# Mass-below-cut evaluation of the first diffusion step on VectorE, rewritten as a clamped sum and a count

A Trainium2 kernel in raw Bass, reviewed for correctness before it was run.

## The reference

~~~python
import numpy as np
import jax
import jax.numpy as jnp
def _softmax(x, axis=-1):
    return jax.nn.softmax(x, axis=axis)
def _gelu(x):
    return jax.nn.gelu(x, approximate=True)
def _silu(x):
    return jax.nn.silu(x)
def _sigmoid(x):
    return jax.nn.sigmoid(x)
def _layernorm(x, axis=-1, eps=1e-05):
    m = jnp.mean(x, axis=axis, keepdims=True)
    v = jnp.var(x, axis=axis, keepdims=True)
    return (x - m) / jnp.sqrt(v + eps)
def _scatter_add(tgt, idx, src, axis=0):
    return tgt.at[idx].add(src)
def _segment_sum(src, seg, n):
    return jax.ops.segment_sum(src, seg, n)
kernel_name = 'mk_adj_preln_d2_adj_r2_905e27'
def setup_inputs(seed: int=0):
    np.random.seed(seed)
    _w = jnp.asarray
    def _rec_inputs():
        import jax
        import jax.numpy as jnp
        _gk = jax.random.key(seed)
        x = -0.0002928 + 1 * jax.random.normal(jax.random.fold_in(_gk, 1), (3327, 256), jnp.float32)
        _w = (1.0 + jnp.arange(3327, dtype=jnp.float32)) ** (-0.5)
        _w = _w / _w.mean()
        _pij = jnp.clip(0.00240457 * _w[:, None] * _w[None, :], 0.0, 1.0)
        _a = jax.random.uniform(jax.random.fold_in(_gk, 2), (3327, 3327)) < _pij
        _a = jnp.logical_or(_a, jnp.eye(3327, dtype=bool))
        _af = _a.astype(jnp.float32)
        adj = _af
        return (x, adj)
    x, adj = _rec_inputs()
    def _L0_gnn_setup():
        import jax, jax.numpy as jnp
        import numpy as np
        N = 4096
        F_IN = 256
        F_OUT = 256
        DENSITY = 0.01
        key = jax.random.key(seed)
        k_x, k_adj, k_w, k_b = jax.random.split(key, 4)
        input_features = jax.random.normal(k_x, (N, F_IN), dtype=jnp.float32)
        adj = (jax.random.uniform(k_adj, (N, N)) < DENSITY).astype(jnp.float32)
        idx = jnp.arange(N)
        adj = adj.at[idx, idx].set(1.0)
        W = jax.random.normal(k_w, (F_IN, F_OUT), dtype=jnp.float32) / np.sqrt(F_IN)
        b = jax.random.normal(k_b, (F_OUT,), dtype=jnp.float32) * 0.01
        return {'input_features': input_features, 'adj': adj, 'W': W, 'b': b}
    _L0_gnn_all = _L0_gnn_setup()
    _L0_gnn_in = {k: v for k, v in _L0_gnn_all.items() if k in ('W', 'b')}
    del _L0_gnn_all
    def _L1_gnn_setup():
        import jax, jax.numpy as jnp
        import numpy as np
        N, D_IN, D_ATTN, STEPS, P_NUC, TAU = (2048, 256, 64, 2, 0.9, 1.0)
        LN_EPS = 1e-05
        def _xavier(key, shape):
            fan_in, fan_out = (shape[-2], shape[-1])
            lim = np.sqrt(6.0 / (fan_in + fan_out))
            return jax.random.uniform(key, shape, jnp.float32, -lim, lim)
        def _adj_from_feats(Xa, W1, W2, W3):
            Q = Xa @ W1
            K = Xa @ W3
            logits = Q @ W2 @ K.T / TAU
            idx = jnp.argsort(-logits, axis=1)
            vals = jnp.take_along_axis(logits, idx, axis=1)
            csum = jnp.cumsum(jax.nn.softmax(vals, axis=1), axis=1)
            k_i = jnp.sum(csum < P_NUC, axis=1) + 1
            ranks = jnp.arange(logits.shape[1])[None, :]
            keep_sorted = ranks < k_i[:, None]
            inv = jnp.argsort(idx, axis=1)
            keep = jnp.take_along_axis(keep_sorted, inv, axis=1)
            masked = jnp.where(keep, logits, -jnp.inf)
            return jax.nn.softmax(masked, axis=1)
        key = jax.random.key(seed)
        ks = jax.random.split(key, 9)
        return {'X': jax.random.normal(ks[0], (N, D_IN), jnp.float32), 'S': jax.random.uniform(ks[1], (N, N), jnp.float32), 'W1': _xavier(ks[2], (D_IN, D_ATTN)), 'W2': _xavier(ks[3], (D_ATTN, D_ATTN)), 'W3': _xavier(ks[4], (D_IN, D_ATTN)), 'U1': _xavier(ks[5], (STEPS, D_IN, D_IN)), 'U2': _xavier(ks[6], (STEPS, D_IN, D_IN)), 'U3': _xavier(ks[7], (STEPS, D_IN, D_IN)), 'gamma': jnp.ones((D_IN,), jnp.float32), 'beta': jnp.zeros((D_IN,), jnp.float32)}
    _L1_gnn_all = _L1_gnn_setup()
    _L1_gnn_in = {k: v for k, v in _L1_gnn_all.items() if k in ('W1', 'W2', 'W3', 'U1', 'U2', 'U3', 'gamma', 'beta')}
    del _L1_gnn_all
    return {'x': x, 'adj': adj, 'L0_gnn_W': _L0_gnn_in['W'], 'L0_gnn_b': _L0_gnn_in['b'], 'L1_gnn_W1': _L1_gnn_in['W1'], 'L1_gnn_W2': _L1_gnn_in['W2'], 'L1_gnn_W3': _L1_gnn_in['W3'], 'L1_gnn_U1': _L1_gnn_in['U1'], 'L1_gnn_U2': _L1_gnn_in['U2'], 'L1_gnn_U3': _L1_gnn_in['U3'], 'L1_gnn_gamma': _L1_gnn_in['gamma'], 'L1_gnn_beta': _L1_gnn_in['beta']}
def reference(x, adj, L0_gnn_W, L0_gnn_b, L1_gnn_W1, L1_gnn_W2, L1_gnn_W3, L1_gnn_U1, L1_gnn_U2, L1_gnn_U3, L1_gnn_gamma, L1_gnn_beta):
    import jax
    import jax.numpy as jnp
    def _L0_gnn_ref(input_features, adj, W, b):
        import jax, jax.numpy as jnp
        import numpy as np
        N = 4096
        F_IN = 256
        F_OUT = 256
        DENSITY = 0.01
        A = (adj != 0).astype(input_features.dtype)
        hidden = input_features @ W + b
        deg = jnp.sum(A, axis=0)
        return A @ hidden / deg[:, None]
    def _L1_gnn_ref(X, S, W1, W2, W3, U1, U2, U3, gamma, beta):
        import jax, jax.numpy as jnp
        import numpy as np
        N, D_IN, D_ATTN, STEPS, P_NUC, TAU = (2048, 256, 64, 2, 0.9, 1.0)
        LN_EPS = 1e-05
        def _xavier(key, shape):
            fan_in, fan_out = (shape[-2], shape[-1])
            lim = np.sqrt(6.0 / (fan_in + fan_out))
            return jax.random.uniform(key, shape, jnp.float32, -lim, lim)
        def _adj_from_feats(Xa, W1, W2, W3):
            Q = Xa @ W1
            K = Xa @ W3
            logits = Q @ W2 @ K.T / TAU
            idx = jnp.argsort(-logits, axis=1)
            vals = jnp.take_along_axis(logits, idx, axis=1)
            csum = jnp.cumsum(jax.nn.softmax(vals, axis=1), axis=1)
            k_i = jnp.sum(csum < P_NUC, axis=1) + 1
            ranks = jnp.arange(logits.shape[1])[None, :]
            keep_sorted = ranks < k_i[:, None]
            inv = jnp.argsort(idx, axis=1)
            keep = jnp.take_along_axis(keep_sorted, inv, axis=1)
            masked = jnp.where(keep, logits, -jnp.inf)
            return jax.nn.softmax(masked, axis=1)
        n = X.shape[0]
        S = S + jnp.eye(n, dtype=X.dtype)
        Rf = S / jnp.clip(S.sum(axis=1, keepdims=True), 1e-12)
        Rb = S / jnp.clip(S.sum(axis=0), 1e-12)[:, None]
        Xf, Xb, Xa = (X, X, X)
        Z = jnp.zeros_like(X)
        for s in range(STEPS):
            A = _adj_from_feats(Xa, W1, W2, W3)
            Xf = Rf @ Xf
            Xb = Rb @ Xb
            Xa = A @ Xa
            Z = Z + (Xf @ U1[s] + Xb @ U2[s] + Xa @ U3[s])
        Y = X + Z
        mu = Y.mean(axis=-1, keepdims=True)
        var = Y.var(axis=-1, keepdims=True)
        return (Y - mu) / jnp.sqrt(var + LN_EPS) * gamma + beta
    h = jnp.maximum(_layernorm(x, axis=-1), 0.0)
    x = x + _L0_gnn_ref(h, adj, L0_gnn_W, L0_gnn_b)
    h = jnp.maximum(_layernorm(x, axis=-1), 0.0)
    x = x + _L1_gnn_ref(h, adj, L1_gnn_W1, L1_gnn_W2, L1_gnn_W3, L1_gnn_U1, L1_gnn_U2, L1_gnn_U3, L1_gnn_gamma, L1_gnn_beta)
    return x
_drawn_inputs = setup_inputs
def setup_inputs(seed=0):
    import zlib
    import numpy as np
    out = dict(_drawn_inputs(seed))
    spreads = {'L1_gnn_gamma': (1.0, 0.2), 'L1_gnn_beta': (0.0, 0.1)}
    factors = {'L0_gnn_b': 4.81}
    for name, (base, spread) in spreads.items():
        noise = np.random.default_rng([zlib.crc32(name.encode()), seed]).standard_normal(out[name].shape)
        drawn = base * np.exp(spread * noise) if base else spread * noise
        out[name] = jnp.asarray(drawn.astype(out[name].dtype))
    for name, factor in factors.items():
        out[name] = (out[name] * factor).astype(out[name].dtype)
    return out
~~~

## The kernel before

This version passed the check below.

Parts that the change does not touch are left out, as marked.

~~~python
import concourse.bass as bass
from concourse import mybir
from contextlib import ExitStack
FP32 = mybir.dt.float32
BF16 = mybir.dt.bfloat16
FP16 = mybir.dt.float16
I32 = mybir.dt.int32
ALU = mybir.AluOpType
ACT = mybir.ActivationFunctionType
AX = mybir.AxisListType
P = 128
N = 3327
D = 256
DA = 64
DC = D // P
NT = (N + P - 1) // P
NP = NT * P
TAIL = N - (NT - 1) * P
EPS = 1e-5
NUCLEUS = 0.9
DMA = 16
BITS = float(1 << 23)
FIRST_T = (0.67657238, 1.78427799)
FIRST_MEAN = (-0.63995741, -0.94682075)
FIRST = (24.118, -122.116)
MEAN_LEAST = -30.0
UNDER_LEAST = 0x3A831000
EVALS = (2, 3)
EVALS_SCALAR = (0, 1)
LATE_AT = (2, 2)
AIM = (9.1, 7.7)
POWER = 1.62
SCALAR_POWER = 1.032
SCALAR_AIM = 0.03
SETTLED = 19.2
CEILING = 1.0001
CLIMB = (1.01, 1.02, 1.05, 1.3, 3.0)
WAYS = 10
WAY = -(-N // WAYS)
PICKS = 24
TAKE = 3.0e38
MARGIN = 10.0
TRIES = 4.0
OVER = 1.000001
HALVES = ((0, NT // 2), (NT // 2, NT))
CHUNK = 1024
LOGIT_CHUNKS = [(c, min(CHUNK, NP - c)) for c in range(0, NP, CHUNK)]
NL = len(LOGIT_CHUNKS)
LOGITS_EARLY = list(range(min(2, NL)))
LOGITS_LATE = list(range(min(2, NL), NL))
FLIP_ADJ = 8
ADJ_GROUPS = [(k, min(FLIP_ADJ, NT - k)) for k in range(0, NT, FLIP_ADJ)]
NA = len(ADJ_GROUPS)
FLIP_P = 4
P_GROUPS = [(k, min(FLIP_P, NT - k)) for k in range(0, NT, FLIP_P)]
NG = len(P_GROUPS)
def graph_layers(nc, x, adj, w0, b0, w1, w2, w3, u1, u2, u3, gamma, beta, out):
    ctx = ExitStack()
    with ctx:
        def sb(name, shape, dt=FP32):
            return ctx.enter_context(nc.sbuf_tensor(name, shape, dt))
        def sem(name):
            return ctx.enter_context(nc.semaphore(name))
        s_dram = nc.dram_tensor("s_scratch", [NT, P, NP], BF16, kind="Internal").ap()
        x1_dram = nc.dram_tensor("x1_scratch", [P, NT * D], FP32, kind="Internal").ap()
        xa_dram = nc.dram_tensor("xa_scratch", [NT, P, D], FP32, kind="Internal").ap()
        q_dram = nc.dram_tensor("q_scratch", [2, NT, DA, P], FP32, kind="Internal").ap()
        y_dram = nc.dram_tensor("y_scratch", [NT, P, D], FP32, kind="Internal").ap()
# ... lines 69 to 79 left out
        scraps = sb("scraps", [P, NP], mybir.dt.uint8)
        terms = scraps[:, 0:N]
        flags_row = scraps[0:1, 0:4 * P].bitcast(FP32)
        probs_t = sb("probs_t", [P, NP])
# ... lines 84 to 138 left out
        point = mine[:, 0:2]
        cut = mine[:, 0:1]
        my_total = mine[:, 2:3]
        my_target = mine[:, 3:4]
# ... lines 143 to 150 left out
        goal = cells[:, 0:1]
        under = sb("under", [P, 1])
        settled = sb("settled", [P, 1], I32)
        ceiling = sb("ceiling", [P, 1])
# ... lines 155 to 166 left out
        junk = spare[:, WAYS * 8 + 2 * PICKS:WAYS * 8 + 3 * PICKS]
        taken_sum = cells[:, 2:3]
        tied = cells[:, 3:4]
        crowded = cells[:, 4:5]
# ... lines 171 to 187 left out
        bank = [ctx.enter_context(nc.psum_tensor(f"bank{i}", [P, 512], FP32)) for i in range(4)]
        lg = [ctx.enter_context(nc.psum_tensor(f"lg{i}", [P, CHUNK], FP32)) for i in range(2)]
# ... lines 190 to 278 left out
        V, A, G, T = nc.vector, nc.scalar, nc.gpsimd, nc.tensor
# ... lines 280 to 287 left out
        def tile3(buf, t):
            return buf[:, t, :] if isinstance(t, int) else buf[:, bass.ds(t, 1), :].rearrange("p a d -> p (a d)")
        def tile4(buf, t, part):
            if isinstance(t, int):
                return buf[:, t, part, :]
            return buf[:, bass.ds(t, 1), part:part + 1, :].rearrange("p a q d -> p (a q d)")
        def dram_tile(buf, t):
            return buf[t] if isinstance(t, int) else buf[bass.ds(t, 1)].rearrange("a p n -> (a p) n")
        def flat(ap):
            return ap.rearrange("p a b -> p (a b)")
# ... lines 298 to 362 left out
        def _(pool):
# ... lines 364 to 385 left out
            def load_adj(t, m, b):
                pool.wait_ge(adj_flipped, (t - 1) * NA + 8)
                pool.wait_ge(x_in, DMA * 2)
                if is_last(t):
                    G.memset(natural[b][:, :], 0.0)
                    pool.drain()
                    pool.dma_start(natural[b][0:TAIL, 0:N], adj[(NT - 1) * P:N, :]).then_inc(nat_in[b], DMA)
                else:
                    pool.dma_start(natural[b][:, 0:N], adj[bass.ds(t * P, P), :]).then_inc(nat_in[b], DMA)
            tiles_loop(pool, load_adj)
            pool.wait_ge(x1_stored, DMA)
            def low_parts(t, m, b):
                pool.wait_ge(fb_ready[0], t + 2)
                G.tensor_tensor(tile4(both, t, 1), xfb[:, :], tile4(both, t, 0), ALU.subtract).then_inc(lo_ready[0], 1)
            tiles_loop(pool, low_parts)
        @block.scalar
        def _(act):
# ... lines 403 to 444 left out
            for s in range(2):
                act.drain()
                r0, r1 = DA * s, DA * (s + 1)
                def exponentials(t, b):
                    act.wait_ge(logits_copied[s], t + 1)
                    A.activation(expo[b][:, 0:N], expo[b][:, 0:N], ACT.Exp, bias=neg_max[b],
                                 accum_out=total[b])
                    act.drain()
                    A.activation(first[:, :], total[b].bitcast(I32), ACT.Copy, scale=FIRST_T[s], bias=FIRST[s] * BITS)
# ... lines 454 to 458 left out
                    if EVALS_SCALAR[s] == 0:
                        last.then_inc(expo_ready[s], 1)
                    else:
                        A.activation(bias[:, :], slack[b].bitcast(I32), ACT.Copy, scale=SCALAR_POWER,
                                     bias=SCALAR_POWER * (SCALAR_AIM * BITS - 256.0 * BITS))
                        act.drain()
                def refine(b, r):
                    if r >= EVALS_SCALAR[s]:
                        return
                    A.activation(unused, expo[b][:, 0:N], ACT.Sign, scale=-1.0, bias=first_cut[b], accum_out=signs[:, :])
                    act.drain()
                    A.activation(unused, expo[b][:, 0:N], ACT.Relu, scale=-1.0, bias=first_cut[b], accum_out=lack[:, :])
                    A.activation(neg_count[:, :], signs[:, :], ACT.Copy, scale=-0.5, bias=-N / 2.0 - 0.25)
                    act.drain()
# ... lines 473 to 477 left out
                    if r == EVALS_SCALAR[s] - 1:
                        last.then_inc(expo_ready[s], 1)
                    else:
                        act.drain()
                def diffused(t):
# ... lines 483 to 486 left out
                    A.activation(xfb[:, 0:D], s_ps[:, 0:D], ACT.Copy, scale=row_inv[:, bass.ds(t, 1)])
                    last = A.activation(xfb[:, D:2 * D], s_ps[:, 0:D] if s == 0 else s_ps[:, D:2 * D], ACT.Copy,
                                        scale=col_inv[:, bass.ds(t, 1)])
                    if s == 0:
# ... lines 491 to 493 left out
                def step(t, m, b):
# ... lines 495 to 520 left out
                    if s == 0:
# ... lines 522 to 524 left out
                        act.dma_start(dram_tile(y_dram, t), y_tile[:, :]).then_inc(y_stored[0], DMA)
                    else:
                        A.activation(tile3(y_all, t), pv_ps[:, 0:D], ACT.Copy).then_inc(y_out[1], 1)
                for t in range(2):
# ... lines 529 to 536 left out
        def _(pe):
# ... lines 538 to 552 left out
            def convolve(t, m, b, first=False):
# ... lines 554 to 559 left out
                for g, (k0, n) in enumerate(ADJ_GROUPS):
                    pe.wait_ge(adj_moved_s if g % 2 else adj_moved_v, t * (NA // 2) + g // 2 + 1)
                    view = flip_ps[g % 2][:, :].bitcast(BF16)
                    for k in range(n):
# ... lines 564 to 606 left out
            for s in range(2):
                r0, r1 = DA * s, DA * (s + 1)
                def logits(t, b, uses, chunks):
                    pe.wait_ge(q_in[s][b], DMA * uses)
                    for c in chunks:
                        c0, w = LOGIT_CHUNKS[c]
                        pe.wait_ge(logits_used[s], t * NL + c + 1)
                        for c1 in range(0, w, 512):
                            n = min(512, w - c1)
                            last = T.matmul(lg[c % 2][:, c1:c1 + n], q_tile[b][r0:r1, :], k_t[r0:r1, c0 + c1:c0 + c1 + n],
                                            start=True, stop=True)
                        last.then_inc(logits_ready[s], 1)
                def diffuse(t, b, uses):
                    pe.wait_ge(s_in[s][b], DMA * uses)
                    pe.wait_ge(fb_ready[s], t + 1)
                    width, src = (D, parts) if s == 0 else (2 * D, both)
                    for k in range(NT):
                        for part in range(2):
# ... lines 625 to 627 left out
                def step(t, m, b):
# ... lines 629 to 652 left out
                        diffuse(t + 1, 1 - b, m + 1 + b)
                    pe.wait_ge(xa_ready[s], t + 3)
                    for c in range(DC):
                        last = T.transpose(pv_ps[:, D + c * P:D + (c + 1) * P], ht[b][:, c * P:(c + 1) * P], ident[:, :])
                    last.then_inc(x_turned[s], 1)
                    pe.wait_ge(x_t_ready[s], t + 1)
                    if s == 0:
                        query_key(t, 1, qk_step[0], qk_out[0])
                    if s == 0:
                        T.matmul(pv_ps[:, 0:D], ident[:, :], tile3(xcur, t), start=True, stop=False)
                    else:
                        pe.wait_ge(y_loaded[1], DMA * (t + 1))
                        T.matmul(pv_ps[:, 0:D], ident[:, :], y_in[:, :], start=True, stop=False)
                    for j, turned_part in enumerate((xfbt[:, 0:DC, :], xfbt[:, DC:2 * DC, :], xt[:, :, :])):
                        for c in range(DC):
                            last = T.matmul(pv_ps[:, 0:D], turned_part[:, c, :], u_sb[:, j, c, :], start=False,
                                            stop=(j == 2 and c == DC - 1))
                    last.then_inc(y_done[s], 1)
                    if s == 0:
                        pe.wait_ge(qk_out[0], (t + 1) * 2 + 2)
                if s == 1:
                    pe.wait_ge(xa_in, DMA)
                    pe.wait_ge(lo_ready[0], NT + 1)
                pe.wait_ge(u_in[s], DMA * 3)
                pe.wait_ge(k_mean, s + 1)
                for t in range(2):
                    logits(t, t, 1, LOGITS_EARLY + LOGITS_LATE)
                diffuse(0, 0, 1)
                tiles_loop(pe, step)
        @block.vector
        def _(dve):
            for slots, count in free_slots:
                dve.sem_inc(slots, count)
            V.memset(xcur[:, NT - 1, :], 0.0).then_inc(x_pad, 1)
            dve.wait_ge(x_in, DMA * 2)
            def norm_stats(src):
                dve.drain()
                tiles_loop(dve, lambda t, m, b: V.bn_stats(tile3(stats, t), tile3(src, t)))
                dve.drain()
                V.tensor_tensor(mean[:, :], stats[:, :, 1], stats[:, :, 4], ALU.add)
                V.tensor_tensor(rstd[:, :], stats[:, :, 1], stats[:, :, 4], ALU.subtract)
                V.tensor_tensor(var[:, :], stats[:, :, 2], stats[:, :, 5], ALU.add)
                dve.drain()
                V.tensor_scalar(mean[:, :], mean[:, :], 0.5, None, ALU.mult)
                V.tensor_tensor(rstd[:, :], rstd[:, :], rstd[:, :], ALU.mult)
                V.tensor_scalar(var[:, :], var[:, :], 1.0 / D, EPS, ALU.mult, ALU.add)
                dve.drain()
                V.scalar_tensor_tensor(out=var[:, :], in0=rstd[:, :], scalar=0.25, in1=var[:, :], op0=ALU.mult,
                                       op1=ALU.add)
                dve.drain()
            def over_features(numbers, t0, t1):
                return numbers[:, t0:t1].rearrange("p (t a) -> p t a", a=1).broadcast_to([P, t1 - t0, D])
            def over_tiles(row, n):
                return row.rearrange("p (a d) -> p a d", a=1).broadcast_to([P, n, D])
            def stds(n):
                dve.nop().then_inc(var_ready, 1)
                dve.wait_ge(std_ready, n)
                V.reciprocal(rstd[:, :], rstd[:, :])
                dve.drain()
            def normalised(dst, src, t):
                V.tensor_scalar(dst, src, mean[:, bass.ds(t, 1)], rstd[:, bass.ds(t, 1)], ALU.subtract, ALU.mult)
                dve.drain()
            def rectified_parts(t, h):
                V.tensor_scalar(h, h, 0.0, None, ALU.max)
                dve.drain()
                V.tensor_copy(tile4(parts, t, 0), h)
                dve.drain()
                V.tensor_tensor(tile4(parts, t, 1), h, tile4(parts, t, 0), ALU.subtract)
                dve.drain()
            norm_stats(xcur)
            stds(1)
            for half, (t0, t1) in enumerate(HALVES):
                h = x1_all[:, t0:t1, :]
                V.tensor_tensor(h, xcur[:, t0:t1, :], over_features(mean, t0, t1), ALU.subtract)
                dve.drain()
                V.scalar_tensor_tensor(out=h, in0=h, scalar=0.0, in1=over_features(rstd, t0, t1), op0=ALU.max,
                                            op1=ALU.mult).then_inc(h_made, 1)
            dve.drain()
            for half, (t0, t1) in enumerate(HALVES):
                dve.wait_ge(high_made, half + 1)
                V.tensor_tensor(parts[:, t0:t1, 1, :], x1_all[:, t0:t1, :], parts[:, t0:t1, 0, :], ALU.subtract)
            dve.drain()
            dve.nop().then_inc(h_ready, 1)
            dve.wait_ge(consts_ready, 1)
            dve.wait_ge(weights_in, DMA * 7)
            def convolve(t, m, b):
                dve.wait_ge(s_stored[b], DMA * (m + 1))
                for g, (k0, n) in enumerate(ADJ_GROUPS):
                    if g % 2 == 0:
                        dve.wait_ge(adj_flipped, t * NA + g + 9)
                        V.tensor_copy(flat(s_tile[b][:, k0:k0 + n, :]), flip_ps[0][:, :].bitcast(BF16)[:, 0:n * P]).then_inc(adj_moved_v, 1)
                dve.wait_ge(conv_done, t + 1)
                V.tensor_tensor(tile3(s_tile[b], t), tile3(s_tile[b], t), ident_bf[:, :], ALU.add).then_inc(s_made, 1)
                dve.wait_ge(proj_done, t + 1)
                V.scalar_tensor_tensor(out=tile3(x1_all, t), in0=b0_sb[:, :], scalar=row_n[:, bass.ds(t, 1)],
                                            in1=pv_ps[:, D:2 * D], op0=ALU.mult, op1=ALU.add).then_inc(proj_out, 1)
            tiles_loop(dve, convolve)
            dve.wait_ge(cols_done, 1)
            V.tensor_copy(col_n[:, :], lg[0][:, 0:NT])
            dve.drain()
            V.tensor_copy(deg_inv[:, :], col_n[:, :])
            dve.drain()
            V.tensor_tensor(deg_inv[:, NT - 1:NT], deg_inv[:, NT - 1:NT], ident[:, P - 1:P], ALU.add)
            dve.drain()
            V.reciprocal(deg_inv[:, :], deg_inv[:, :])
            for sums, inverse in ((row_n, row_inv), (col_n, col_inv)):
                V.tensor_scalar(inverse[:, :], sums[:, :], 1.0, 1e-12, ALU.add, ALU.max)
                dve.drain()
                V.reciprocal(inverse[:, :], inverse[:, :])
            dve.drain()
            V.tensor_scalar(real_row[:, :], ident[:, P - 1:P], -1.0, 1.0, ALU.mult, ALU.add)
            dve.drain()
            def first_result(t, m, b):
                V.scalar_tensor_tensor(out=tile3(x1_all, t), in0=tile3(x1_all, t), scalar=deg_inv[:, bass.ds(t, 1)],
                                       in1=tile3(xcur, t), op0=ALU.mult, op1=ALU.add)
            tiles_loop(dve, first_result)
            dve.drain()
            dve.nop().then_inc(x1_ready, 1)
            norm_stats(x1_all)
            stds(2)
            def second_norm(t, m, b):
                dve.wait_ge(first_turned, t + 1)
                normalised(ht[b][:, :], tile3(x1_all, t), t)
                rectified_parts(t, ht[b][:, :])
                V.tensor_copy(tile3(xcur, t), ht[b][:, :]).then_inc(tile_ready, 1)
            tiles_loop(dve, second_norm)
            dve.drain()
            dve.nop().then_inc(second_ready, 1)
            def exps(b, c0, c1):
                if isinstance(b, int):
                    return expo_all[:, b, c0:c1]
                return expo_all[:, bass.ds(b, 1), c0:c1].rearrange("p a n -> p (a n)")
            def of_two(buf, b):
                return buf[:, b:b + 1] if isinstance(b, int) else buf[:, bass.ds(b, 1)]
            def found_of(b, c0, c1):
                if isinstance(b, int):
                    return found[:, b, c0:c1]
                return found[:, bass.ds(b, 1), c0:c1].rearrange("p a n -> p (a n)")
            for s in range(2):
                def copy_logits(t, b, chunks):
                    for c in chunks:
                        c0, w = LOGIT_CHUNKS[c]
                        dve.wait_ge(logits_ready[s], t * NL + c + 1)
                        V.tensor_scalar(exps(b, c0, c0 + w), lg[c % 2][:, 0:w], 1.0, None, ALU.mult, ALU.max,
                                             accum_out=maxes[:, c:c + 1]).then_inc(logits_used[s], 1)
                    if NL - 1 not in chunks:
                        return
                    dve.drain()
                    V.tensor_reduce(out=top[:, :], in_=maxes[:, :], axis=AX.X, op=ALU.max)
                    dve.drain()
                    V.tensor_scalar(of_two(centre_all, b), exps(b, N, N + 1), top[:, :], MEAN_LEAST, ALU.subtract, ALU.max)
                    V.tensor_scalar(of_two(neg_max_all, b), top[:, :], -1.0, None, ALU.mult).then_inc(logits_copied[s], 1)
                def mass_under(b, out):
                    V.scalar_tensor_tensor(out=out, in0=exps(b, 0, N), scalar=cut, in1=exps(b, 0, N),
                                           op0=ALU.is_lt, op1=ALU.mult, accum_out=under[:, :])
                def evaluate(b, r):
                    V.tensor_scalar(goal, cut, AIM[s], my_slack, ALU.mult, ALU.add)
                    if s == 1 and r == 0:
                        V.scalar_tensor_tensor(out=bracket[:, :], in0=ends_t[:, :], scalar=my_total, in1=ends_c[:, :],
                                               op0=ALU.mult, op1=ALU.add)
                    mass_under(b, terms)
                    dve.drain()
                    if s == 0:
                        V.scalar_tensor_tensor(out=weight[:, :], in0=under[:, :].bitcast(I32), scalar=float(UNDER_LEAST),
                                               in1=goal.bitcast(I32), op0=ALU.max, op1=ALU.subtract)
                        dve.drain()
                        V.scalar_tensor_tensor(out=cut.bitcast(I32), in0=weight[:, :], scalar=-POWER, in1=cut.bitcast(I32),
                                               op0=ALU.mult, op1=ALU.add)
                        dve.drain()
                        return
                    V.tensor_tensor(point[:, 1:2], under[:, :], goal, ALU.subtract)
                    dve.drain()
                    V.tensor_scalar(which[:, :], sides[:, :], point[:, 1:2], 0.0, ALU.mult, ALU.is_gt)
                    dve.drain()
                    V.copy_predicated(bracket[:, :].rearrange("p (a d) -> p a d", a=2),
                                      which[:, :].rearrange("p (a d) -> p a d", a=2),
                                      point.rearrange("p (a d) -> p a d", a=1).broadcast_to([P, 2, 2]))
                    dve.drain()
                    V.tensor_tensor(reach[:, :], bracket[:, 2:4], bracket[:, 0:2], ALU.subtract)
                    dve.drain()
                    V.reciprocal(weight[:, :], reach[:, 1:2])
                    V.tensor_tensor(reach[:, 0:1], reach[:, 0:1], bracket[:, 3:4], ALU.mult)
                    dve.drain()
                    V.scalar_tensor_tensor(out=cut, in0=weight[:, :], scalar=reach[:, 0:1], in1=bracket[:, 0:1],
                                           op0=ALU.mult, op1=ALU.add)
                    dve.drain()
                def settle(b):
                    V.scalar_tensor_tensor(out=weight[:, :], in0=bracket[:, 2:3], scalar=AIM[s], in1=bracket[:, 1:2],
                                           op0=ALU.mult, op1=ALU.add)
                    dve.drain()
                    V.scalar_tensor_tensor(out=settled[:, :], in0=bracket[:, 0:1], scalar=SETTLED, in1=weight[:, :],
                                           op0=ALU.mult, op1=ALU.is_ge)
                    dve.drain()
                    V.copy_predicated(cut, settled[:, :], bracket[:, 2:3])
                    dve.drain()
                def find_odd(flags, t):
                    if is_last(t):
                        V.tensor_tensor(flags, flags, real_row[:, :], ALU.mult)
                        dve.drain()
                    V.tensor_copy(odd[:, 0:1], flags)
                    dve.drain()
                    V.transpose(odd_t[:, :], odd[:, :])
                    dve.drain()
                    V.tensor_reduce(out=odd_q[:, :], in_=odd_t[:, :], axis=AX.X, op=ALU.max)
                    dve.drain()
                    for q in range(4):
                        V.tensor_copy(odd4[0:1, q:q + 1], odd_q[32 * q:32 * q + 1, :])
                    dve.drain()
                    V.tensor_reduce(out=odd_n[:, :], in_=odd4[:, 0:4], axis=AX.X, op=ALU.max)
                    dve.drain()
                def keep_flags(b):
                    V.tensor_tensor_scan(csum[:, 1:9], top8[:, :], top8[:, :], mass, ALU.add, ALU.max)
                    dve.drain()
                    V.tensor_scalar(keep8[:, :], csum[:, 0:8], my_target, None, ALU.is_lt)
                    dve.drain()
                def take_picked(b, t):
                    V.tensor_tensor(pick[:, :], top8[:, :], keep8[:, :], ALU.mult)
                    dve.drain()
                    V.tensor_reduce(out=least[:, :], in_=pick[:, :], axis=AX.X, op=ALU.add)
                    dve.drain()
                    V.scalar_tensor_tensor(out=pick[:, :], in0=keep8[:, :], scalar=-1.0, in1=pick[:, :],
                                           op0=ALU.add, op1=ALU.add)
                    V.tensor_tensor(mass, mass, least[:, :], ALU.add)
                    dve.drain()
                    V.match_replace(out=window[:, :], in_to_replace=pick[:, :], in_values=window[:, :],
                                    imm_value=-1.0)
                    V.tensor_tensor(below[:, :], mass, my_target, ALU.is_lt)
                    dve.drain()
                    find_odd(below[:, :], t)
                def rank(b):
                    mass_under(b, window[:, 0:N])
                    dve.drain()
                    V.scalar_tensor_tensor(out=mass, in0=under[:, :], scalar=-1.0, in1=my_total, op0=ALU.mult,
                                           op1=ALU.add)
                    for w in range(WAYS):
                        V.max(out=best[:, w * 8:(w + 1) * 8], in_=window[:, w * WAY:(w + 1) * WAY])
                    dve.drain()
                    V.max(out=sorted_e[:, 0:8], in_=best)
                    dve.drain()
                    V.match_replace(out=rest[:, :], in_to_replace=sorted_e[:, 0:8], in_values=best, imm_value=-1.0)
                    dve.drain()
                    V.max(out=sorted_e[:, 8:16], in_=rest[:, :])
                    dve.drain()
                    V.match_replace(out=rest[:, :], in_to_replace=sorted_e[:, 8:16], in_values=rest[:, :], imm_value=-1.0)
                    dve.drain()
                    V.max(out=sorted_e[:, 16:24], in_=rest[:, :])
                    dve.drain()
                    V.tensor_tensor_scan(prefix[:, 1:PICKS + 1], sorted_e[:, :], sorted_e[:, :], mass, ALU.add, ALU.max)
                    dve.drain()
                    V.tensor_scalar(past, prefix[:, 0:PICKS], my_target, None, ALU.is_ge)
                    V.scalar_tensor_tensor(out=taken, in0=prefix[:, 0:PICKS], scalar=my_target, in1=sorted_e[:, :],
                                           op0=ALU.is_lt, op1=ALU.mult, accum_out=taken_sum[:, :])
                    dve.drain()
                    V.tensor_tensor_reduce(out=junk, in0=past, in1=sorted_e[:, :], scale=1.0, scalar=0.0,
                                           op0=ALU.mult, op1=ALU.max, accum_out=below[:, :])
                    V.scalar_tensor_tensor(out=astray[:, :], in0=past[:, 0:1], scalar=1.0, in1=past[:, PICKS - 1:PICKS],
                                           op0=ALU.add, op1=ALU.subtract)
                    dve.drain()
                    V.tensor_scalar(junk, taken, below[:, :], 0.0, ALU.is_equal, ALU.add, accum_out=tied[:, :])
                    V.tensor_scalar(rest[:, 0:WAYS], eighths, below[:, :], 0.0,
                                    ALU.is_gt, ALU.add, accum_out=crowded[:, :])
                    dve.drain()
                def flag(ties):
                    if not ties:
                        V.scalar_tensor_tensor(out=tied, in0=tied, scalar=crowded, in1=astray[:, :], op0=ALU.add, op1=ALU.add)
                    else:
                        V.tensor_scalar(equal, ranks[:, :], tied, below[:, :], ALU.is_lt, ALU.mult)
                        V.tensor_scalar(tied, tied, 8.0, crowded, ALU.is_gt, ALU.add)
                        dve.drain()
                        V.tensor_tensor(tied, tied, astray[:, :], ALU.add)
                    dve.drain()
                def take(b, ties):
                    if ties:
                        if isinstance(b, int):
                            V.match_replace(out=window[:, 0:N], in_to_replace=equal, in_values=exps(b, 0, N), imm_value=TAKE)
                        else:
                            with dve.If(b < 1):
                                V.match_replace(out=window[:, 0:N], in_to_replace=equal, in_values=exps(0, 0, N), imm_value=TAKE)
                            with dve.Else():
                                V.match_replace(out=window[:, 0:N], in_to_replace=equal, in_values=exps(1, 0, N), imm_value=TAKE)
                            dve.end_ifs()
                        dve.drain()
                    V.scalar_tensor_tensor(out=window[:, 0:N], in0=window[:, 0:N] if ties else exps(b, 0, N),
                                           scalar=below[:, :], in1=exps(b, 0, N), op0=ALU.is_gt, op1=ALU.mult)
                    V.tensor_tensor(kept[:, :], taken_sum[:, :], mass, ALU.add)
                def move_cut(b):
                    V.tensor_scalar(cut, cut, CEILING, None, ALU.min)
                    dve.drain()
                    V.tensor_scalar(weight[:, :], cut, MARGIN, my_slack, ALU.mult, ALU.add)
                    V.tensor_scalar(under[:, :], under[:, :], 1e-30, None, ALU.max)
                    V.tensor_reduce(out=reach[:, 0:1], in_=eighths, axis=AX.X, op=ALU.max)
                    V.tensor_scalar(which[:, 0:1], crowded, 0.0, None, ALU.is_gt)
                    V.tensor_scalar(which[:, 1:2], past[:, 0:1], 0.0, None, ALU.is_gt)
                    dve.drain()
                    V.reciprocal(under[:, :], under[:, :])
                    V.tensor_scalar(reach[:, 0:1], reach[:, 0:1], sorted_e[:, PICKS - 1:PICKS], OVER, ALU.max, ALU.mult)
                    dve.drain()
                    V.tensor_scalar(reach[:, 1:2], weight[:, :], under[:, :], cut, ALU.mult, ALU.mult)
                    dve.drain()
                    V.tensor_scalar(reach[:, 1:2], reach[:, 1:2], CEILING, None, ALU.min)
                    V.copy_predicated(cut, which[:, 0:1], reach[:, 0:1])
                    dve.drain()
                    V.copy_predicated(cut, which[:, 1:2], reach[:, 1:2])
                    dve.drain()
                def climb(b):
                    for grow in CLIMB:
                        mass_under(b, terms)
                        dve.drain()
                        V.tensor_scalar(weight[:, :], under[:, :], my_slack, grow - 1.0, ALU.is_le, ALU.mult)
                        dve.drain()
                        V.scalar_tensor_tensor(out=cut, in0=weight[:, :], scalar=cut, in1=cut, op0=ALU.mult,
                                               op1=ALU.add)
                        dve.drain()
                    mass_under(b, terms)
                    dve.drain()
                    V.tensor_scalar(settled[:, :], under[:, :], my_slack, None, ALU.is_le)
                    dve.drain()
                    V.copy_predicated(cut, settled[:, :], ceiling[:, :])
                    dve.drain()
                def step(t, m, b):
                    other = 1 - b if isinstance(b, int) else dve.snap(b * -1 + 1)
                    dve.wait_ge(expo_ready[s], t + 1)
                    V.tensor_copy(cut, found_of(b, 0, 1))
                    V.tensor_copy(mine[:, 2:5], found_of(b, 1, 4))
                    if is_last(t):
# ... lines 978 to 993 left out
                    dve.wait_ge(flags_in[s], DMA * (t + 1))
                    V.tensor_reduce(out=odd_n[:, :], in_=flags_row[0:1, 0:TAIL if is_last(t) else P], axis=AX.X, op=ALU.max)
                    dve.drain()
                    left = dve.alloc_register(nc.get_next_instruction_name() + "_left")
# ... lines 998 to 1000 left out
                    with dve.Else():
                        V.memset(tries, TRIES)
                        with dve.While(left):
# ... lines 1004 to 1007 left out
                            find_odd(tied, t)
                            V.tensor_scalar(tries, tries, -1.0, None, ALU.add)
                            dve.drain()
                            V.scalar_tensor_tensor(out=again, in0=tries, scalar=0.0, in1=odd_n[:, :], op0=ALU.is_gt,
# ... lines 1012 to 1015 left out
                        with dve.While(left):
                            climb(b)
                            mass_under(b, window[:, 0:N])
                            dve.drain()
                            V.scalar_tensor_tensor(out=mass, in0=under[:, :], scalar=-1.0, in1=my_total, op0=ALU.mult,
                                                   op1=ALU.add)
                            dve.drain()
# ... lines 1023 to 1026 left out
                            with dve.While(left):
# ... lines 1028 to 1031 left out
                                dve.reg_load(left, odd_n[0:1, 0:1])
                            V.scalar_tensor_tensor(out=window[:, 0:N], in0=window[:, 0:N], scalar=0.0, in1=exps(b, 0, N),
                                                   op0=ALU.max, op1=ALU.subtract, accum_out=kept[:, :])
                            dve.drain()
                    dve.end_ifs()
# ... lines 1037 to 1040 left out
                if s == 0:
                    dve.wait_ge(first_qk_out, 2 * NT + 2)
                else:
                    dve.wait_ge(qk_out[0], 2 * NT + 2)
                V.tensor_reduce(out=k_sum[r0:r1], in_=k_t[r0:r1, 0:N], axis=AX.X, op=ALU.add)
                dve.drain()
                V.tensor_scalar(k_t[r0:r1, N:N + 1], k_sum[r0:r1], 1.0 / N, None, ALU.mult).then_inc(k_mean, 1)
                if s == 1:
                    dve.wait_ge(p_flipped[0], NT * NG + 1)
# ... lines 1050 to 1058 left out
            tiles_loop(dve, lambda t, m, b: V.tensor_scalar(tile3(y_all, t), tile3(y_all, t), mean[:, bass.ds(t, 1)],
                                                            rstd[:, bass.ds(t, 1)], ALU.subtract, ALU.mult))
            dve.drain()
            dve.wait_ge(x1_in, DMA * 3)
# ... lines 1063 to 1069 left out
_INS = ["x", "adj", "L0_gnn_W", "L0_gnn_b", "L1_gnn_W1", "L1_gnn_W2", "L1_gnn_W3", "L1_gnn_U1", "L1_gnn_U2",
        "L1_gnn_U3", "L1_gnn_gamma", "L1_gnn_beta"]
def kernel(**inputs):
# ... lines 1073 to 1077 left out
    for name in _INS:
        a = np.ascontiguousarray(inputs[name])
        arrays[f"in_{name}"] = a
        args.append(nc.dram_tensor(f"in_{name}", a.shape, mybir.dt.from_np(a.dtype), kind="ExternalInput").ap())
    args.append(nc.dram_tensor("result", (N, D), FP32, kind="ExternalOutput").ap())
# ... lines 1083 to 1086 left out
~~~

## The change

In the first of the two attention steps, each trial cut needs the sum of the exponentials below it. Instead of one compare-and-multiply pass that reads the exponentials as two tensor streams, the new code makes two single-source `tensor_scalar` passes. One accumulates the sum of `min(e, cut)` and the other the count of `e >= cut`; the mass below is the sum minus `cut` times the count. The second step keeps `mass_under`, and the ranking that follows still measures the mass exactly.

~~~diff
--- before.py
+++ after.py
@@ -809,11 +809,19 @@
                     V.tensor_scalar(goal, cut, AIM[s], my_slack, ALU.mult, ALU.add)
                     if s == 1 and r == 0:
                         V.scalar_tensor_tensor(out=bracket[:, :], in0=ends_t[:, :], scalar=my_total, in1=ends_c[:, :],
                                                op0=ALU.mult, op1=ALU.add)
-                    mass_under(b, terms)
-                    dve.drain()
-                    if s == 0:
+                    if s == 1:
+                        mass_under(b, terms)
+                        dve.drain()
+                    else:
+                        V.tensor_scalar(terms, exps(b, 0, N), cut, None, ALU.min, ALU.add, accum_out=under[:, :])
+                        V.tensor_scalar(terms, exps(b, 0, N), cut, None, ALU.is_ge, ALU.add, accum_out=taken_sum)
+                        dve.drain()
+                        V.tensor_tensor(taken_sum, taken_sum, cut, ALU.mult)
+                        dve.drain()
+                        V.tensor_tensor(under[:, :], under[:, :], taken_sum, ALU.subtract)
+                        dve.drain()
                         V.scalar_tensor_tensor(out=weight[:, :], in0=under[:, :].bitcast(I32), scalar=float(UNDER_LEAST),
                                                in1=goal.bitcast(I32), op0=ALU.max, op1=ALU.subtract)
                         dve.drain()
                         V.scalar_tensor_tensor(out=cut.bitcast(I32), in0=weight[:, :], scalar=-POWER, in1=cut.bitcast(I32),
~~~

## The check

The check is the build for the chip, then a run in the instruction-level simulator with its race detector on. The run must end, and the outputs must be finite and agree with the reference within bounds. The ways it can end:

A. it passes
B. a data race: two accesses to the same memory (SBUF, PSUM or DRAM) that nothing orders, a PSUM bank conflict among them
C. a semaphore race: a wait that different increments can meet, or an increment or clear that is not ordered with a wait and can change what the wait sees
D. deadlock or hang: instructions wait on each other for ever, whether the build finds the cycle, the simulator stops, or the run times out
E. NaN or inf turns up in an output or on the way
F. wrong values: finite, but they differ from the reference by more than the check allows
G. a read of memory that was never written or still holds another tile's data, or an access out of bounds
H. the build refuses the kernel: no space, an operand or instruction that the hardware rules do not allow, or a check of the builder such as low-precision accumulation
I. the chip stops the program with an error

## The review, before the run

**Same-engine order on `terms` (least trust).** Both passes write all of `terms = scraps[:, 0:N]`, and no drain separates them. This is a write after a write on one VectorE queue, and nobody reads the bytes in between.
- The queue is strict FIFO, so the second write follows the first, and the values stored in `terms` are never used.
- The open question is whether the race detector treats an undrained earlier write as unordered with a later write.
- The visible code does not settle it. `rank` sends two neighbouring dump outputs to different buffers (`junk` and `rest[:, 0:WAYS]`), and the ScalarE `refine` drains between its two writes to `unused`. Both could be avoidance of this case.
- On the other side, `flag(True)` reads `tied` and then overwrites it with no drain. That is a write after a read.

**Read after write.** These are closed.
- `under` and `taken_sum` are drained before `V.tensor_tensor(taken_sum, taken_sum, cut, ALU.mult)`.
- That product is drained before the subtraction, and the subtraction is drained before `weight`.
- `goal` is written first and read several drains later.
- `cut` is written only after all its readers have drained.

**`taken_sum` reuse.** It is `cells[:, 2:3]`, apart from `goal` (column 0), `tied` (3) and `crowded` (4). `rank` rewrites it through `accum_out=taken_sum[:, :]` after the evaluations, and `take` reads it after that. The next tile's evaluation comes later on the same queue, so no live value is lost.

**`flags_row` aliasing.** It shares bytes 0 to 511 of partition 0 with `terms`. The step waits on `flags_in[s]` and reduces the row before any later evaluation. The evaluation's writes are drained before the tile's flags exist. This ordering is the same as before.

**Semaphores and PSUM.** The change adds no increment or wait and touches no bank. The `return` stays in the s = 0 branch, so step 1 still runs its bracket code.

**Instruction form.**
- `None` as second scalar with an accumulating second op already appears in `copy_logits` (`1.0, None, ALU.mult, ALU.max`).
- A per-partition scalar with an add accumulator appears in the `tied` and `crowded` counts.
- The uint8 dump with an fp32 accumulator was already used by `scalar_tensor_tensor`. What is new is that dump on `tensor_scalar`. If its accumulator summed the rounded bytes, the trial cuts would be poor, so a small chance stays on H and F.
- All operands start at partition 0.

**Algebra.** An element equal to `cut` adds `cut` to the first sum and one to the count, so it cancels. That matches the old strict `is_lt`. If `cut` rises above every exponential, the count is 0 and the result is the whole total. The exponentials are at most about 1, so `min` leaves the uint8 dump in range.

**Cancellation.** The clamped sum is at most the row total. Near the goal the mass below is about a tenth of it, so about one decimal digit is lost from fp32 sums of 3327 terms. That is roughly 1e-5 relative.
- A slightly negative result is harmless. Its bits read as a negative int32, and `op0=ALU.max` with `UNDER_LEAST` (about 1e-3) replaces it.
- `0 * cut` cannot give NaN. From the 1e-3 floor, one update raises `cut` by tens of octaves at most, far from overflow.

**Effect of an imprecise cut.** `rank` recomputes the mass with `mass_under(b, window[:, 0:N])`. It flags rows whose crossing lies outside the 24 picks, and the retry and climb loops handle those. A small perturbation of the trial cut therefore does not change which entries are kept.

**Uninitialised reads.** The passes read only `exps(b, 0, N)` and `cut`, as before, after `expo_ready`.

The double write to `terms` remains the one real doubt. FIFO execution and the absence of any reader make a pass somewhat more likely.

A 0.56, B 0.29, C 0.01, D 0.02, E 0.01, F 0.05, G 0.01, H 0.04, I 0.01

Forecast: A

## The result

The version failed with a data race.

~~~text
RaceCondition: Single-core race (core 0)
WRITE(scraps) without proper synchronization with prior op WRITE(scraps) which is DVE instruction #359, but this WRITE is only synchronized with DVE instructions through #357.
Prior Instruction I-3727 : DVE TensorScalarPtr out=[dt.uint8@scraps_set:[[3328, 128], [1, 3327]], dt.float32@under_set:[[1, 128], [1, 1]]] in=[dt.float32@expo_set:R[DVE_tmp_3732][[6656, 128], [1, 3327]], dt.float32@mine_set:[[5, 128], [1, 1]]] op0=AluOpType.min reverse0=False op1=AluOpType.add reverse1=False apply_transpose=False is_tensor_scalar_addr=False is_scalar_tensor_tensor=False is_tensor_tensor_scan=False negate_second_output=False 
Current Instruction I-3734 : DVE TensorScalarPtr out=[dt.uint8@scraps_set:[[3328, 128], [1, 3327]], dt.float32@cells_set+2:[[8, 128], [1, 1]]] in=[dt.float32@expo_set:R[DVE_tmp_3732][[6656, 128], [1, 3327]], dt.float32@mine_set:[[5, 128], [1, 1]]] op0=AluOpType.is_ge reverse0=False op1=AluOpType.add reverse1=False apply_transpose=False is_tensor_scalar_addr=False is_scalar_tensor_tensor=False is_tensor_tensor_scan=False negate_second_output=False 
~~~

## The repair

A later version passed the same check. Against the failing version:

~~~diff
--- before.py
+++ after.py
@@ -809,18 +809,19 @@
                     V.tensor_scalar(goal, cut, AIM[s], my_slack, ALU.mult, ALU.add)
                     if s == 1 and r == 0:
                         V.scalar_tensor_tensor(out=bracket[:, :], in0=ends_t[:, :], scalar=my_total, in1=ends_c[:, :],
                                                op0=ALU.mult, op1=ALU.add)
                     if s == 1:
                         mass_under(b, terms)
                         dve.drain()
                     else:
                         V.tensor_scalar(terms, exps(b, 0, N), cut, None, ALU.min, ALU.add, accum_out=under[:, :])
+                        dve.drain()
                         V.tensor_scalar(terms, exps(b, 0, N), cut, None, ALU.is_ge, ALU.add, accum_out=taken_sum)
                         dve.drain()
                         V.tensor_tensor(taken_sum, taken_sum, cut, ALU.mult)
                         dve.drain()
                         V.tensor_tensor(under[:, :], under[:, :], taken_sum, ALU.subtract)
                         dve.drain()
                         V.scalar_tensor_tensor(out=weight[:, :], in0=under[:, :].bitcast(I32), scalar=float(UNDER_LEAST),
                                                in1=goal.bitcast(I32), op0=ALU.max, op1=ALU.subtract)
                         dve.drain()
~~~

## Why

**The fault.** In the s = 0 branch of `evaluate`, two consecutive VectorE instructions write the same scratch bytes with nothing between them that counts as ordering:

- `V.tensor_scalar(terms, exps(b, 0, N), cut, None, ALU.min, ALU.add, accum_out=under[:, :])`
- `V.tensor_scalar(terms, exps(b, 0, N), cut, None, ALU.is_ge, ALU.add, accum_out=taken_sum)`

`terms` is `scraps[:, 0:N]`, so each pass writes 3327 uint8 elements on 128 partitions. The accumulators do not collide, because one goes to `under` and the other to column 2 of `cells`. Only the elementwise output that each pass throws away overlaps.

**How the message arises.** The prior instruction has `op0=AluOpType.min` and writes `under_set`; the current one has `op0=AluOpType.is_ge` and writes `cells_set+2`. Both list `dt.uint8@scraps_set:[[3328, 128], [1, 3327]]` as output. They belong to one evaluation, since the drain after the `is_ge` pass would already cover the `min` pass of an earlier one.

The detector puts the prior write at DVE #359 and finds the current write synchronised only "through #357". So it does not accept issue order on VectorE as ordering for two writes. It wants a drain or a semaphore wait after the first write. The message does not say what #358 is. The write of `goal`, issued just before the `min` pass without a drain, would fit.

In the version before, each printed write of `terms` came from `mass_under(b, terms)` and was followed at once by `dve.drain()`, in `evaluate` and in `climb` alike. One pass per evaluation needed one drain. The rewrite made two passes into the same dump and kept only the drain after the second.

**The repair.** The single added line, `dve.drain()` between the two passes, removes the fault. The first write is complete before the second is issued, so the detector sees the pair as ordered. This is real ordering and no suppression of the check. It does not change any value the printed code uses: no printed line reads `terms`, and `flags_row`, which shares its first 512 bytes on partition 0, is read only after a wait on `flags_in[s]`. It costs one more drain per evaluation in the first step.

Nothing else differs between the two versions. The passing run therefore also clears the rest of the rewrite under this check: the uint8 dump on `tensor_scalar` with an fp32 accumulator, the `None` second scalar, the reuse of `taken_sum`, and the subtraction of `cut` times the count. The three later drains, before the multiply, before the subtraction and before the `weight` instruction, order reads after writes of `under` and `taken_sum` and have no part in this fault.

A second dump buffer for the `is_ge` pass would also separate the writes, given the space for it (not run).

**Not settled.** The failing run shows only one race, though the repair leaves none that the check reports. The loop trip is not given; the operand `R[DVE_tmp_3732]` shows only that `b` was a register there.

## On a chip

Probably only the checker objects. The Trainium skill (PSUM — Partial Sum Buffer) calls the VectorE queue strict FIFO, and no printed line reads `terms`. `flags_row` shares some of its bytes but is read only after a wait on `flags_in[s]`, so even mixed bytes there should reach no result. The skill measures same-engine reads after writes with no semaphore between consecutive instructions, which do go stale, but nothing shown measures two undrained writes to the same bytes.

## The review in hindsight

The review named the right pair of lines as the place of least trust, gave B 0.29, and still forecast A. The step that went wrong is "FIFO execution and the absence of any reader make a pass somewhat more likely." It left the detector's rule open, but leaned towards a check that cares whether the bytes are used, or that counts queue order on one engine as ordering. A race check compares accesses to memory; a dump that nobody reads is still a write.

The evidence set against the fault was of another kind. `flag(True)` reads `tied` and then overwrites it, which is a write after a read, and says nothing about two writes.

The code leaned the other way. No printed line of the passing version makes two VectorE writes to the same bytes without a drain or a semaphore chain between them. Every printed `mass_under(b, terms)` has a `dve.drain()` right behind it, and the change is the first to break that pattern. Those drains also serve reads of `under`, so they do not prove the rule, but a wholly missing precedent deserved more than 0.29.

The closings of algebra, cancellation, `taken_sum` reuse and operand form are borne out by the repaired version, which passes with all of that unchanged.

## What to carry to other kernels

When one pass is split into two on the same engine, look at every output of both, including the elementwise result that is thrown away for the sake of `accum_out`. In a kernel with hand-placed synchronisation under this race detector, two VectorE writes to the same bytes of a scratch buffer need a drain or a semaphore between them, even on one in-order queue and even if nobody reads the bytes. When looking for precedent in a passing version, match the kind of hazard: an undrained write after a read does not vouch for an undrained write after a write.
